# A change to a kernel

A Trainium2 kernel in raw Bass. Each change is traced through the code before it is run; then its result is given, and at the end why.

## The inputs

From the reference program:

~~~python
kernel_name = 'mk_prb_d1_jaxref_r4_eef77a'
_drawn_inputs = setup_inputs
def setup_inputs(seed: int=0):
    np.random.seed(seed)
    _w = jnp.asarray
    def _L0_attn_setup():
        import jax, jax.numpy as jnp
        import numpy as np
        B, T, D, H = (2, 512, 256, 16)
        DH = D // H
        ROPE_BASE = 10000.0
        def _rope(Xh, cos, sin):
            x0 = Xh[..., 0::2]
            x1 = Xh[..., 1::2]
            r0 = cos * x0 - sin * x1
            r1 = sin * x0 + cos * x1
            return jnp.stack((r0, r1), axis=-1).reshape(Xh.shape)
        key = jax.random.key(seed)
        ks = jax.random.split(key, 5)
        s = 1.0 / np.sqrt(D)
        return {'X': jax.random.normal(ks[0], (B, T, D), dtype=jnp.float32), 'W_q': jax.random.normal(ks[1], (D, D), dtype=jnp.float32) * s, 'W_k': jax.random.normal(ks[2], (D, D), dtype=jnp.float32) * s, 'W_v': jax.random.normal(ks[3], (D, D), dtype=jnp.float32) * s, 'W_o': jax.random.normal(ks[4], (D, D), dtype=jnp.float32) * s}
    _L0_attn_in = _L0_attn_setup()
    def _L0_ffn_setup():
        import jax, jax.numpy as jnp
        import numpy as np
        FP8_E4M3_MAX = 448.0
        def fake_quant_fp8(t):
            amax = jnp.max(jnp.abs(t))
            scale = FP8_E4M3_MAX / jnp.maximum(amax, 1e-12)
            q = (t * scale).astype(jnp.float8_e4m3fn).astype(jnp.float32)
            return q / scale
        key = jax.random.key(seed)
        k1, k2, k3 = jax.random.split(key, 3)
        d_in, d_out = (256, 256)
        x = jax.random.normal(k1, (4, 2048, d_in), dtype=jnp.float32)
        weight = jax.random.normal(k2, (d_out, d_in), dtype=jnp.float32) * (1.0 / np.sqrt(d_in))
        bias = jax.random.normal(k3, (d_out,), dtype=jnp.float32) * 0.01
        return {'x': x, 'weight': weight, 'bias': bias}
    _L0_ffn_in = _L0_ffn_setup()
    _d = {'L0_attn_X': _L0_attn_in['X'], 'L0_attn_W_q': _L0_attn_in['W_q'], 'L0_attn_W_k': _L0_attn_in['W_k'], 'L0_attn_W_v': _L0_attn_in['W_v'], 'L0_attn_W_o': _L0_attn_in['W_o'], 'L0_ffn_weight': _L0_ffn_in['weight'], 'L0_ffn_bias': _L0_ffn_in['bias']}
    _x0 = _d['L0_attn_X']
    _d['L0_attn_X'] = jax.random.normal(jax.random.fold_in(jax.random.key(seed), 1), (8, 512, 256), dtype=_x0.dtype)
    del _x0
    return _d
def setup_inputs(seed=0):
    import zlib
    import numpy as np
    out = dict(_drawn_inputs(seed))
    spreads = {}
    factors = {'L0_ffn_bias': 8.0}
    for name, (base, spread) in spreads.items():
        noise = np.random.default_rng([zlib.crc32(name.encode()), seed]).standard_normal(out[name].shape)
        drawn = base * np.exp(spread * noise) if base else spread * noise
        out[name] = jnp.asarray(drawn.astype(out[name].dtype))
    for name, factor in factors.items():
        out[name] = (out[name] * factor).astype(out[name].dtype)
    return out
~~~

## The kernel

This version passes the check below. Parts that the changes do not touch are left out, as marked.

~~~python
from contextlib import ExitStack
import numpy as np
import concourse.bass as bass
from concourse import mybir
F32 = mybir.dt.float32
BF16 = mybir.dt.bfloat16
F32R = mybir.dt.float32r
U32 = mybir.dt.uint32
ALU = mybir.AluOpType
ACT = mybir.ActivationFunctionType
AX = mybir.AxisListType
P = 128
NB, T, D = 8, 512, 256
H, DH = 16, 16
J = DH // 2
NQ = T // P
NC = D // P
HG = 4
NG = H // HG
SLOTS = 5 * NG
LEAD = 10
PAIR = 2 * T
SCALE = float(DH) ** -0.5
EPS = 1e-5
FP8_MAX = 448.0
NEG = -3.0e38
Q_PARTS = ((0, 1), (0, 1, 2), (0,))
K_PARTS = ((0, 1, 2), (0,), (0, 1))
ROWS = 6 * DH
VW = DH + 1
SHIFT = 2
MAX_BANKS = [[(0, 3, 0)], [(0, 0, 0), (0, 2, P)], [(1, 3, 0)], [(1, 0, 0), (1, 2, P)], [(0, 1, 0), (1, 1, 2 * P)]]
BANKS = H // 2 * len(MAX_BANKS)
ITEMS = H * NQ
ITEMS_UP_TO = [sum(len(MAX_BANKS[i % len(MAX_BANKS)]) for i in range(f + 1)) for f in range(BANKS)]
assert BANKS == 2 * SLOTS and ITEMS_UP_TO[-1] == ITEMS
OFFSETS = {("v", 0): 0, ("mt", 1): 1, ("v", 1): 2, ("o", 0): 23, ("o", 1): 24, ("o", 2): 25, ("mt", 2): 6, ("o", 3): 26,
           ("at", 0): 26, ("at", 1): 27, ("fin", 0): 28, ("at", 2): 29, ("fin", 1): 30, ("qk", 0): -30, ("mt", 3): 11,
           ("at", 3): 31, ("fin", 2): 32, ("qk", 1): -28, ("qk", 2): -26, ("fin", 3): 34, ("qk", 3): -24, ("mt", 0): -4}
SPREAD = [(17, "spread", 0, 0), (18, "spread", 0, 1)]
def schedule():
    order = {key: i for i, key in enumerate(OFFSETS)}
    items = [(SLOTS * n + off, order[kind, k], kind, n, k) for (kind, k), off in OFFSETS.items() for n in range(NB)
             if (kind, n) != ("qk", 0)]
    items += [(slot, len(order), kind, n, k) for slot, kind, n, k in SPREAD]
    return [(slot, kind, n, k) for slot, _, kind, n, k in sorted(items)]
SHARED = schedule()
SHARED_BANK = {item[1:]: i % 2 for i, item in enumerate(SHARED)}
FIRST_SLOT, END_SLOT = -LEAD, SLOTS * NB + 16
HALVES = 2 * SLOTS
ST_BANK = [i % 2 for i in range(HALVES)]
ST_BEFORE = [i - 2 for i in range(HALVES)]
def shared_at(slot, *kinds):
    return [item[1:] for item in SHARED if item[0] == slot and item[1] in kinds]
def exponent_slot(slot):
    n, s = divmod(slot, SLOTS)
    return (n, s) if 0 <= n < NB else None
def maximum_slot(slot):
    return exponent_slot(slot + LEAD)
def batch_at(slot, offset, first=0):
    n, rest = divmod(slot - offset, SLOTS)
    return n if rest == 0 and first <= n < NB else None
def quant_slot(n):
    return 23 if n == 0 else SLOTS * n + 16
def quant_at(slot, step):
    return [n for n in range(NB) if quant_slot(n) + step == slot]
def wait_past(eng, sem, count):
    if not (isinstance(count, int) and count <= 0):
        eng.wait_ge(sem, count)
def unit_parts(u, half):
    if u < 2:
        return [(2 * u + half, 0, 0)]
    if u < 4:
        return [(2 * (u - 2) + half, 3, 0), (2 * (u - 2) + half, 1, P)]
    return [(2 * half + i, 2, 2 * P * i) for i in range(2)]
def attention_ffn_block(nc, x, wq, wk, wv, wo, wf, bias, cos, sin, out):
    with ExitStack() as ctx:
        def sb(name, shape, dt=F32):
            return ctx.enter_context(nc.sbuf_tensor(name, shape, dt))
        def pb(name, shape):
            return ctx.enter_context(nc.psum_tensor(name, shape, F32))
        def sem(name):
            return ctx.enter_context(nc.semaphore(name))
# ... lines 84 to 90 left out
        ident = sb("ident", [P, P])
        ones2 = sb("ones2", [2, P])
        causal = sb("causal", [P, T], BF16)
        xnT = sb("xnT", [P, NB, NC, T])
        q_st = sb("q_st", [P, 2, H, T], BF16)
        k_st = sb("k_st", [P, 2, H, T], BF16)
# ... lines 97 to 102 left out
        parts = sb("parts", [P, 2, 3, 2, T], BF16)
        scratch = sb("scratch", [P, 3, T], BF16)
        rowmax = sb("rowmax", [P, ITEMS])
        shift = sb("shift", [ITEMS // NG, SHIFT, P], BF16)
# ... lines 107 to 129 left out
        def x_of(n):
            return xnT[:, n].rearrange("p c (u d) -> p (c u) d", d=D)
# ... lines 132 to 138 left out
        shared = {item: m_ps[bank] for item, bank in SHARED_BANK.items()}
        first_ps = m_ps + s_ps[0:2]
        turn_ps = (st_ps[0], o_ps)
        qk_dram = nc.dram_tensor("qk_parts", [2, 2, 3, 2, J, H, T], BF16, kind="Internal").ap()
        shift_dram = nc.dram_tensor("shift_rows", [2, SHIFT, ITEMS // NG, P], BF16, kind="Internal").ap()
        w_qk_in = sem("w_qk_in")
        w_in = sem("w_in")
        x_in = [sem(f"x_in{n}") for n in range(NB)]
        res_in = sem("res_in")
        parts_out = sem("parts_out")
        stack_in = [sem(f"stack_in{g}") for g in range(NG)]
        shift_out = [sem(f"shift_out{i}") for i in range(2)]
        shift_in = [sem(f"shift_in{i}") for i in range(2)]
        y_out = sem("y_out")
        consts = sem("consts")
        ln_stat = sem("ln_stat")
        ln_agg = sem("ln_agg")
        ln_ve = sem("ln_ve")
        ln_rstd = sem("ln_rstd")
        xn_done = sem("xn_done")
        xn_turned = sem("xn_turned")
        xnT_copied = sem("xnT_copied")
        amax_done = sem("amax_done")
        wquant = sem("wquant")
# ... lines 163 to 168 left out
        wo_scaled = sem("wo_scaled")
        st_full = sem("st_full")
        s_full = sem("s_full")
        full = {k: sem(f"{k}_full") for k in ("qk", "v", "o", "at", "fin", "mt", "spread")}
        pv_done = sem("pv_done")
        exp_done = sem("exp_done")
        max_done = sem("max_done")
# ... lines 176 to 181 left out
        fin_done = sem("fin_done")
        shift_hi = sem("shift_hi")
        shift_done = sem("shift_done")
# ... lines 185 to 188 left out
        rotated = [sem(f"rotated{w}") for w in range(2)]
        hi_done = [sem(f"hi_done{w}") for w in range(2)]
        rem_done = [sem(f"rem_done{w}") for w in range(2)]
        mid_done = [sem(f"mid_done{w}") for w in range(2)]
        low_done = [sem(f"low_done{w}") for w in range(2)]
# ... lines 194 to 197 left out
        xq_done = sem("xq_done")
        res_done = sem("res_done")
        reader = {"qk": (roped, 4), "v": (v_copied, 2), "o": (normed, 4), "at": (at_copied, 4),
                  "fin": (fin_done, 4), "mt": (shift_done, 4)}
        def rotated_in(n, w):
            return heads[:, 0:2, :] if (n, w) == (0, 1) else rot[:, :, :]
        def rotate(eng, n, w):
            eng.wait_ge(roped, 4 * n + 2 * w + 2)
            if n > 0:
                eng.wait_ge(low_done[1 - w], n + w)
            if (n, w) == (1, 0):
                eng.wait_ge(low_done[0], 1)
            dst = rotated_in(n, w)
            eng.tensor_tensor(dst[:, 0, :], prod[:, 0, :], prod[:, 2, :], ALU.subtract).then_inc(rotated[w], 1)
            eng.tensor_tensor(dst[:, 1, :], prod[:, 1, :], prod[:, 3, :], ALU.add).then_inc(rotated[w], 1)
        def remainder(eng, n, w):
            eng.wait_ge(rotated[w], 2 * n + 2)
            eng.wait_ge(hi_done[w], n + 1)
            buf = rotated_in(n, w)
            eng.tensor_tensor(buf, buf, parts[:, w, 0], ALU.subtract).then_inc(rem_done[w], 1)
        def low(eng, n, w):
            eng.wait_ge(mid_done[w], n + 1)
            eng.tensor_tensor(parts[:, w, 2], rotated_in(n, w), parts[:, w, 1], ALU.subtract).then_inc(low_done[w], 1)
        block = ctx.enter_context(nc.Block())
        @block.sync
        def _(eng):
            def load_x(n):
                eng.dma_start(x_of(n), x[n].rearrange("(n p) d -> p n d", p=P)).then_inc(x_in[n], 16)
            def qk_view(par, which):
                return qk_dram[par, which].rearrange("t r j h n -> (j h) (t r) n")
            def query_stacks(n):
                eng.wait_ge(low_done[0], n + 1)
                eng.dma_start(qk_view(n % 2, 0),
                              parts[:, 0].rearrange("p t r n -> p (t r) n")).then_inc(parts_out, 16)
                eng.wait_ge(parts_out, 32 * n + 16)
                for g in range(2):
                    read_stack(n, g, "q")
            def key_stacks(n):
                eng.wait_ge(low_done[1], n + 1)
                eng.dma_start(qk_view(n % 2, 1),
                              parts[:, 1].rearrange("p t r n -> p (t r) n")).then_inc(parts_out, 16)
                eng.wait_ge(parts_out, 32 * n + 32)
                for g in range(NG):
                    read_stack(n, g, "k")
                    if g >= 2:
                        read_stack(n, g, "q")
            def read_stack(n, g, which):
                if n >= 2:
                    eng.wait_ge(st_full, HALVES * (n - 2) + 10 * (g + 1))
                h0 = g * HG
                par = n % 2
                dst, runs, w = (q_st, Q_PARTS, 0) if which == "q" else (k_st, K_PARTS, 1)
                src = qk_dram[par, w].rearrange("t r j h n -> (t r j) h n")
                row = 0
                for run_ in runs:
                    rows = DH * len(run_)
                    eng.dma_start(dst[row:row + rows, par, h0:h0 + HG, :],
                                  src[DH * run_[0]:DH * run_[0] + rows, h0:h0 + HG, :]).then_inc(stack_in[g], 16)
                    row += rows
            def shift_rows(n, g):
                c = NG * n + g
                eng.wait_ge(shift_done, c + 1)
                eng.dma_start(shift_dram[c % 2].rearrange("t a n -> a t n"), shift[:, :, :])\
                   .then_inc(shift_out[c % 2], 16)
                eng.wait_ge(shift_out[c % 2], 16 * (c // 2 + 1))
                eng.dma_start(q_st[ROWS:ROWS + SHIFT, n % 2, g * HG:(g + 1) * HG, :],
                              shift_dram[c % 2].rearrange("t a n -> t (a n)").rearrange(
                                  "t (h n) -> t h n", h=HG)).then_inc(shift_in[c % 2], 16)
            def load_residual(n):
                wait_past(eng, y_out, 16 * n)
                eng.dma_start(x_res[:, :, :], x[n].rearrange("(n p) d -> p n d", p=P)).then_inc(res_in, 16)
            def store(n):
                to = out[n].rearrange("(n p) d -> p n d", p=P)
                if n < NB - 1:
                    eng.wait_ge(fin_done, 4 * n + 4)
                    eng.dma_start(to, x_res[:, :, :]).then_inc(y_out, 16)
                else:
                    for qb in range(NQ):
                        eng.wait_ge(fin_done, 4 * n + qb + 1)
                        eng.dma_start(to[:, qb, :], x_res[:, qb, :]).then_inc(y_out, 16)
# ... lines 278 to 284 left out
            for dst, src in ((wf_sb, wf), (wv_sb[:, :, :], wv), (wo_sb[:, :, :], wo)):
                eng.dma_start(dst, src.rearrange("(c p) n -> p c n", p=P)).then_inc(w_in, 16)
            eng.dma_start(bias_sb[:, :], bias.partition_broadcast(P)).then_inc(w_in, 16)
            query_stacks(0)
            key_stacks(0)
            for slot in range(FIRST_SLOT, END_SLOT):
                for off, g in ((-3, 0), (2, 1), (7, 2), (12, 3)):
                    n = batch_at(slot, off)
                    if n is not None:
                        shift_rows(n, g)
                n = batch_at(slot, -22, 1)
                if n is not None:
                    query_stacks(n)
                n = batch_at(slot, -17, 1)
                if n is not None:
                    key_stacks(n)
                n = batch_at(slot, 37 - SLOTS)
                if n is not None and n > 0:
                    store(n - 1)
# ... lines 304 to 309 left out
        def _(eng):
# ... lines 311 to 319 left out
            def invert(n):
                p = n % 2
                eng.wait_ge(ln_ve, 2 * n + 2)
                wait_past(eng, xn_done, NQ * (n - 1))
                eng.tensor_tensor(rstd[:, p, :], ve[:, p, :], half[:, :], ALU.pow).then_inc(ln_rstd, 1)
                eng.wait_ge(ln_rstd, 2 * n + 1)
                eng.tensor_tensor(shift_x[:, p, :], nmean[:, p, :], rstd[:, p, :], ALU.mult).then_inc(ln_rstd, 1)
            def fill_ones(par):
                eng.memset(k_st[ROWS:ROWS + SHIFT, par, :, :].rearrange("p h t -> p (h t)").bitcast(F32),
                           float(np.array([0x3F803F80], np.uint32).view(np.float32)[0])).then_inc(consts, 1)
            def split_weights(w):
                parts_of, raw = ((w_parts[0], wq_sb), (w_parts[1], wk_sb))[w]
                eng.wait_ge(w_high, w + 1)
                eng.tensor_tensor(parts_of[:, 1], raw, parts_of[:, 0].bitcast(F32), ALU.subtract).then_inc(w_split, 1)
            def split_x(n):
                eng.wait_ge(x_high, n)
                wait_past(eng, full["qk"], 4 * n if n > 1 else 0)
                eng.tensor_tensor(x_parts[:, 1], xnT[:, n], x_parts[:, 0].bitcast(F32), ALU.subtract)\
                   .then_inc(x_split, 1)
            def mask(n, s):
                u = s % 5
                if u < 2:
                    ap, pat = prob[u].rearrange("p (h q) -> p h q", h=2)[:, :, 0:P], [[0, 2], [1, P]]
                elif u < 4:
                    ap = prob[u].rearrange("p (h q) -> p h q", h=2)[:, :, 0:2 * P]
                    pat = [[0, 2], [0, 2], [1, P]]
                else:
                    ap, pat = prob[u].rearrange("p (h q) -> p h q", h=4)[:, :, 0:P], [[0, 4], [1, P]]
                eng.wait_ge(exp_done, HALVES * n + 2 * (s + 1))
                eng.sem_inc(mask_begun)
                eng.affine_select(out=ap, in_=ap, compare_op=ALU.is_ge, fill=0.0, base=0,
                                  pattern=pat, channel_multiplier=-1).then_inc(masked, 1)
# ... lines 352 to 355 left out
            fill_ones(0)
            eng.wait_ge(consts, 7)
            remainder(eng, 0, 0)
            invert(2)
            low(eng, 0, 0)
            split_weights(0)
            split_weights(1)
            split_x(1)
            for n in range(3, 7):
                invert(n)
            eng.memset(v_sb[:, :, :, :], 1.0).then_inc(consts, 1)
            eng.wait_ge(consts, 8)
            fill_ones(1)
            eng.wait_ge(consts, 9)
            for slot in range(FIRST_SLOT, END_SLOT):
# ... lines 371 to 373 left out
                    split_x(n)
                if at is not None:
                    mask(*at)
                if slot == -8:
                    invert(7)
                for off, step, w in ((-27, rotate, 0), (-25, remainder, 0), (-23, low, 0),
                                     (-22, rotate, 1), (-20, remainder, 1), (-18, low, 1)):
                    n = batch_at(slot, off, 1)
# ... lines 382 to 404 left out
        def _(eng):
            def statistics(n):
                p = n % 2
                eng.wait_ge(x_in[n], 16)
                for t in range(NQ):
                    eng.bn_stats(stats[:, p, t, :], x_of(n)[:, t, :]).then_inc(ln_stat, 1)
                eng.wait_ge(ln_stat, NQ * (n + 1))
                eng.sem_inc(agg_begun)
                for t in range(NQ):
                    eng.bn_aggr(mv_b[:, p, t, :], stats[:, p, t, :]).then_inc(ln_agg, 1)
                eng.wait_ge(ln_agg, NQ * (n + 1))
                wait_past(eng, ln_rstd, 2 * (n - 1))
                eng.tensor_scalar(ve[:, p, :], mv_b[:, p, :, 1], EPS, None, ALU.add).then_inc(ln_ve, 1)
                eng.tensor_scalar(nmean[:, p, :], mv_b[:, p, :, 0], -1.0, None, ALU.mult).then_inc(ln_ve, 1)
            def largest(n):
                eng.wait_ge(xnT_copied, 2 * (n + 1))
                eng.tensor_reduce(amax[:, n:n + 1], x_of(n), AX.XY, ALU.max,
                                  apply_absolute_value=True).then_inc(amax_done, 1)
            def rope(n, k, bank):
                r, w = k % 2, k // 2
                eng.wait_ge(full["qk"], 4 * n + k + 1)
                if r == 0:
                    wait_past(eng, rotated[1 - w], 2 * (n + w))
                a, c = (prod[:, 0, :], prod[:, 1, :]) if r == 0 else (prod[:, 3, :], prod[:, 2, :])
                eng.tensor_tensor(a, bank[:, :], cos_sb[:, :], ALU.mult)
                eng.tensor_tensor(c, bank[:, :], sin_sb[:, :], ALU.mult).then_inc(roped, 1)
            def weight_step(s):
                nw = NC * D
                if s == 16:
                    eng.wait_ge(w_in, 16 * 4)
                    eng.tensor_reduce(amax[:, NB:NB + 1], wf_sb[:, :, :], AX.XY, ALU.max,
                                      apply_absolute_value=True).then_inc(amax_done, 1)
                    eng.wait_ge(amax_done, NB + 1)
                    eng.tensor_reduce(amax2[:, 0:1], amax[:, 0:NB], AX.X, ALU.max).then_inc(amax_done, 1)
                    eng.tensor_copy(amax2[:, 1:2], amax[:, NB:NB + 1]).then_inc(amax_done, 1)
                if s == 17:
                    eng.wait_ge(full["spread"], 1)
                    eng.tensor_reduce(amax_r[:, :], shared["spread", 0, 0][0:2, 0:P], AX.X, ALU.max).then_inc(wquant, 1)
                    eng.wait_ge(consts, 6)
                    eng.wait_ge(wquant, 1)
                    eng.tensor_scalar(amax_d[:, :], ident[0:2, 0:2], amax_r[:, 0:1], None, ALU.mult)\
                       .then_inc(wquant, 1)
                if s == 18:
                    eng.wait_ge(full["spread"], 2)
                    eng.tensor_scalar(amax_b[:, :], shared["spread", 0, 1][:, 0:2], 1e-12, None, ALU.max)\
                       .then_inc(wquant, 1)
                    eng.wait_ge(wquant, 3)
                    eng.reciprocal(inv[:, :], amax_b[:, :]).then_inc(wquant, 1)
                    eng.tensor_scalar(unscale[:, :], amax_b[:, :], 1.0 / FP8_MAX, None, ALU.mult).then_inc(wquant, 1)
                    eng.wait_ge(wquant, 5)
                    eng.tensor_scalar(scale[:, :], inv[:, :], FP8_MAX, None, ALU.mult).then_inc(wquant, 1)
                    eng.tensor_tensor(both[:, :], unscale[:, 0:1], unscale[:, 1:2], ALU.mult).then_inc(wquant, 1)
                if s == 20:
                    eng.wait_ge(wf_scaled, 1)
                    eng.tensor_scalar(qe[:, 0:nw].bitcast(U32), qv[:, 0:nw].bitcast(U32), 0x7F800000, None,
                                      ALU.bitwise_and).then_inc(qw_exp, 1)
                    eng.wait_ge(qw_exp, 1)
                    eng.tensor_scalar(qe[:, 0:nw], qe[:, 0:nw], 2.0 ** -6, 1.5 * 2.0 ** 20, ALU.max, ALU.mult)\
                       .then_inc(wquant, 1)
            def row_max(n, f):
                pair, m = divmod(f, len(MAX_BANKS))
                at = BANKS * n + f
                eng.wait_ge(s_full, at + 1)
                if f % (BANKS // NG) == 0 and n > 0:
                    eng.wait_ge(full["mt"], NG * (n - 1) + f // (BANKS // NG) + 1)
                eng.sem_inc(max_begun)
                for h, qb, col in MAX_BANKS[m]:
                    e = (2 * pair + h) * NQ + qb
                    w = P * (qb + 1)
                    eng.tensor_tensor_reduce(scratch[:, at % 3, col:col + w], s_ps[at % 3][:, col:col + w],
                                             causal[:, T - w:T], 1.0, NEG, ALU.add, ALU.max,
                                             rowmax[:, e:e + 1]).then_inc(max_done, 1)
# ... lines 477 to 493 left out
            def split_max(n, g, bank):
                c = NG * n + g
                rows = ITEMS // NG
                eng.wait_ge(full["mt"], c + 1)
                if c > 0:
                    eng.wait_ge(shift_out[(c - 1) % 2], 16 * ((c - 1) // 2 + 1))
                eng.tensor_scalar(shift[:, 0, :], bank[0:rows, 0:P], -1.0, None, ALU.mult).then_inc(shift_hi, 1)
                eng.wait_ge(shift_hi, c + 1)
                eng.scalar_tensor_tensor(out=shift[:, 1, :], in0=bank[0:rows, 0:P], scalar=-1.0,
                                         in1=shift[:, 0, :], op0=ALU.mult, op1=ALU.subtract)\
                   .then_inc(shift_done, 1)
# ... lines 505 to 510 left out
            rope(0, 2, first_ps[2])
            rope(0, 3, first_ps[3])
            rotate(eng, 0, 1)
            statistics(2)
            remainder(eng, 0, 1)
            statistics(3)
            low(eng, 0, 1)
            for n in range(4, 7):
                statistics(n)
            for slot in range(FIRST_SLOT, END_SLOT):
                at = maximum_slot(slot)
                if at is not None:
                    n, s = at
                    row_max(n, 2 * s)
                    row_max(n, 2 * s + 1)
                if slot == -9:
                    statistics(7)
                if slot in range(1, 2 * NB, 2):
                    largest(slot // 2)
                weight_step(slot)
# ... lines 531 to 540 left out
        def _(eng):
            def normalise(n):
                p = n % 2
                eng.wait_ge(ln_rstd, 2 * n + 2)
                for t in range(NQ):
                    eng.activation(x_of(n)[:, t, :], x_of(n)[:, t, :], ACT.Identity, bias=shift_x[:, p, t:t + 1],
                                   scale=rstd[:, p, t:t + 1]).then_inc(xn_done, 1)
            def copy_turned(n):
                eng.wait_ge(xn_turned, 2 * n + 2)
                for c in range(NC):
                    eng.copy(xnT[:, n, c, :], turn_ps[c][:, :]).then_inc(xnT_copied, 1)
            def high(n, w):
                eng.wait_ge(rotated[w], 2 * n + 2)
                wait_past(eng, parts_out, 32 * n)
                eng.copy(parts[:, w, 0], rotated_in(n, w)).then_inc(hi_done[w], 1)
            def middle(n, w):
                eng.wait_ge(rem_done[w], n + 1)
                eng.copy(parts[:, w, 1], rotated_in(n, w)).then_inc(mid_done[w], 1)
            def high_x(n):
                wait_past(eng, full["qk"], 4 * n if n > 1 else 0)
                eng.copy(x_parts[:, 0], xnT[:, n]).then_inc(x_high, 1)
            def exp(n, s):
                g, u = divmod(s, 5)
                if n > 0 or g > 0:
                    eng.wait_ge(pv_done, 12 * n + 3 * (g - 1) + (1, 1, 2, 2, 3)[u])
                for half in range(2):
                    eng.wait_ge(st_full, 2 * (SLOTS * n + s) + half + 1)
                    eng.activation(prob[u][:, half * T:(half + 1) * T], st_ps[ST_BANK[2 * s + half]][:, :],
                                   ACT.Exp, scale=SCALE).then_inc(exp_done, 1)
            def copy_v(n, i, bank):
                eng.wait_ge(full["v"], 2 * n + i + 1)
                if i == 0:
                    wait_past(eng, pv_done, 12 * n)
                eng.copy(v_sb[:, 2 * i:2 * i + 2, :, 0:DH],
                         bank[:, :].rearrange("p (k h w) -> p k h w", k=2, h=H)).then_inc(v_copied, 1)
            def copy_heads(n, g):
                eng.wait_ge(pv_done, 12 * n + 3 * (g + 1))
                if g == 0:
                    wait_past(eng, full["o"], 4 * n)
                eng.copy(heads[:, g, :], o_ps[:, :]).then_inc(heads_copied, 1)
            def copy_at(n, qb, bank):
                eng.wait_ge(full["at"], 4 * n + qb + 1)
                wait_past(eng, full["fin"], 4 * n + max(qb - 1, 0))
                eng.copy(attnT[:, qb % 2, :, :], bank[:, 0:D].rearrange("p (c n) -> p c n", c=NC))\
                   .then_inc(at_copied, 1)
# ... lines 586 to 594 left out
            for parts_of, raw in zip(w_parts, (wq_sb, wk_sb)):
                eng.copy(parts_of[:, 0], raw).then_inc(w_high, 1)
            high_x(1)
            normalise(2)
            copy_turned(2)
            for slot in range(FIRST_SLOT, END_SLOT):
                if slot == 0:
                    eng.wait_ge(w_split, 2)
# ... lines 603 to 606 left out
                at = exponent_slot(slot)
                if at is not None:
                    exp(*at)
                if slot in range(-10, -5):
                    normalise(slot + 13)
                if slot in range(-9, -4):
                    copy_turned(slot + 12)
                if slot == 19:
                    eng.wait_ge(wquant, 7)
                    eng.mul(qv[:, 0:nw], wf_sb[:, :, :].rearrange("p c n -> p (c n)"), scale[:, 1:2])\
# ... lines 617 to 628 left out
                    copy_heads(n, NG - 1)
                for n, i in [(n, i) for _, n, i in shared_at(slot - 1, "v")]:
                    copy_v(n, i, shared["v", n, i])
                for n, qb in [(n, qb) for _, n, qb in shared_at(slot, "at")]:
                    copy_at(n, qb, shared["at", n, qb])
                for g in range(NG - 1):
                    n = batch_at(slot, 5 * g + 7)
# ... lines 636 to 641 left out
        @block.tensor
        def _(eng):
            eng.wait_ge(consts, 6)
            def turn_rows(n):
                eng.wait_ge(xn_done, NQ * (n + 1))
                wait_past(eng, xnT_copied, 2 * n)
                for c in range(NC):
                    for t in range(NQ):
                        mm = eng.transpose(turn_ps[c][:, t * P:(t + 1) * P],
                                           x_of(n)[:, t, c * P:(c + 1) * P], ident[:, :])
                    mm.then_inc(xn_turned, 1)
            def project_whole(k):
                if k == 0:
                    eng.wait_ge(w_qk_in, 16 * 4)
                    eng.wait_ge(xnT_copied, 2)
                w = (wq_sb, wk_sb)[k // 2]
                for c in range(NC):
                    mm = eng.matmul(first_ps[k][:, :], w[:, c, k % 2, :], xnT[:, 0, c, :],
                                    start=(c == 0), stop=(c == NC - 1))
                mm.then_inc(full["qk"], 1)
# ... lines 662 to 669 left out
            def scores(n, s, between):
                g, u = divmod(s, 5)
                if u == 0:
                    c = NG * n + g
                    eng.wait_ge(shift_in[c % 2], 16 * (c // 2 + 1))
                for half in range(2):
                    i = 2 * s + half
                    wait_past(eng, exp_done, HALVES * n + ST_BEFORE[i] + 1)
# ... lines 678 to 684 left out
                        between()
            def scores_for_max(n, f):
                pair, m = divmod(f, len(MAX_BANKS))
                if f % (BANKS // NG) == 0:
                    g = f // (BANKS // NG)
                    eng.wait_ge(stack_in[g], 16 * 6 * (n + 1))
                wait_past(eng, max_done, ITEMS * n + (ITEMS_UP_TO[f - 3] if f >= 3 else ITEMS_UP_TO[f - 3] - ITEMS))
                bank = s_ps[(BANKS * n + f) % 3]
                for i, qb, col in MAX_BANKS[m]:
                    h = 2 * pair + i
                    mm = eng.matmul(bank[:, col:col + (qb + 1) * P],
                                    q_st[0:ROWS, n % 2, h, qb * P:(qb + 1) * P],
                                    k_st[0:ROWS, n % 2, h, 0:(qb + 1) * P], start=True, stop=True)
                mm.then_inc(s_full, 1)
            def project_v(n, i, bank):
                for t in range(2):
                    for c in range(NC):
                        mm = eng.matmul(bank[:, t * D:(t + 1) * D], xnT[:, n, c, (2 * i + t) * P:(2 * i + t + 1) * P],
                                        wv_sb[:, c, :], start=(c == 0), stop=(c == NC - 1))
                return mm
# ... lines 705 to 729 left out
            def turn_max(n, g, bank):
                per = ITEMS // NG
                eng.wait_ge(max_done, ITEMS * n + per * (g + 1))
                return eng.transpose(bank[0:per, 0:P], rowmax[:, per * g:per * (g + 1)], ident[:, :])
# ... lines 734 to 756 left out
            def bank_free(item):
                kind, n, k = item
                at = [i[1:] for i in SHARED].index(item)
                if at >= 2:
                    kind, n, k = SHARED[at - 2][1:]
                    if kind == "spread":
                        eng.wait_ge(wquant, 1 + 2 * k)
                    else:
                        done, per = reader[kind]
                        eng.wait_ge(done, per * n + k + 1)
                else:
                    eng.wait_ge(roped, at + 1)
            do = {"qk": project, "v": project_v, "o": turn_heads, "at": turn_attn, "fin": outputs,
                  "mt": turn_max, "spread": spread_maxima}
            turn_rows(0)
            project_whole(0)
            project_whole(1)
            turn_rows(1)
            project_whole(2)
            project_whole(3)
            turn_rows(2)
            for slot in range(FIRST_SLOT, END_SLOT):
                if slot == 0:
                    eng.wait_ge(xnT_copied, 2 * NB)
                    eng.wait_ge(consts, 9)
                    eng.wait_ge(w_in, 16 * 4)
                at, ahead = exponent_slot(slot), maximum_slot(slot)
                def first_maximum():
                    if ahead is not None:
                        scores_for_max(ahead[0], 2 * ahead[1])
# ... lines 787 to 789 left out
                    first_maximum()
                if ahead is not None:
                    scores_for_max(ahead[0], 2 * ahead[1] + 1)
                if slot in range(-9, -4):
                    turn_rows(slot + 12)
                for item in shared_at(slot, *do):
                    bank_free(item)
                    do[item[0]](item[1], item[2], shared[item]).then_inc(full[item[0]], 1)
# ... lines 798 to 806 left out
def kernel(L0_attn_X, L0_attn_W_q, L0_attn_W_k, L0_attn_W_v, L0_attn_W_o, L0_ffn_weight, L0_ffn_bias):
    import concourse.bacc as bacc
    from concourse.bass_utils import run_bass_kernel_spmd
    def turned(w):
        return np.ascontiguousarray(np.asarray(w).T)
    def pairs(w):
        return np.ascontiguousarray(np.asarray(w).reshape(H, J, 2, D).transpose(3, 2, 1, 0).reshape(D, 2, J * H))
# ... lines 814 to 821 left out
    args = [nc.dram_tensor(f"{k}_dram", a.shape, F32, kind="ExternalInput").ap() for k, a in arrays.items()]
    args.append(nc.dram_tensor("out_dram", (NB, T, D), F32, kind="ExternalOutput").ap())
# ... lines 824 to 827 left out
~~~

## The check

Each version is built for the chip and then run in the instruction-level simulator with its race detector on. The run must end, and the outputs must be finite and agree with the reference within bounds. A version can fail by a data race, a semaphore race, a deadlock, NaN or inf, wrong values, a read of memory that it has not written, or a refusal by the build. The simulator fills memory that was never written with NaN and refuses most reads of bytes that still belong to an earlier tile.

## Change 1, to the kernel above

~~~diff
--- before.py
+++ after.py
@@ -24,8 +24,9 @@
 EPS = 1e-5
 FP8_MAX = 448.0
 NEG = -3.0e38
-Q_PARTS = ((0, 1), (0, 1, 2), (0,))
-K_PARTS = ((0, 1, 2), (0,), (0, 1))
+Q_ENTRIES = (0, 1, 0, 1, 2, 0)
+K_ENTRIES = (0, 1, 2, 0, 0, 1)
+STACK = 16 * 2 * len(Q_ENTRIES)
 ROWS = 6 * DH
 VW = DH + 1
 SHIFT = 2
@@ -38,11 +39,13 @@
            ("at", 0): 26, ("at", 1): 27, ("fin", 0): 28, ("at", 2): 29, ("fin", 1): 30, ("qk", 0): -30, ("mt", 3): 11,
            ("at", 3): 31, ("fin", 2): 32, ("qk", 1): -28, ("qk", 2): -26, ("fin", 3): 34, ("qk", 3): -24, ("mt", 0): -4}
 SPREAD = [(17, "spread", 0, 0), (18, "spread", 0, 1)]
+LATE_NORM = {2: -8, 3: -6, 4: -4, 5: -2, 6: 3, 7: 7}
 def schedule():
     order = {key: i for i, key in enumerate(OFFSETS)}
     items = [(SLOTS * n + off, order[kind, k], kind, n, k) for (kind, k), off in OFFSETS.items() for n in range(NB)
              if (kind, n) != ("qk", 0)]
     items += [(slot, len(order), kind, n, k) for slot, kind, n, k in SPREAD]
+    items += [(slot, len(order), "ln", n, c) for n, slot in LATE_NORM.items() for c in range(NC)]
     return [(slot, kind, n, k) for slot, _, kind, n, k in sorted(items)]
 SHARED = schedule()
 SHARED_BANK = {item[1:]: i % 2 for i, item in enumerate(SHARED)}
@@ -139,15 +142,13 @@
         shared = {item: m_ps[bank] for item, bank in SHARED_BANK.items()}
         first_ps = m_ps + s_ps[0:2]
         turn_ps = (st_ps[0], o_ps)
-        qk_dram = nc.dram_tensor("qk_parts", [2, 2, 3, 2, J, H, T], BF16, kind="Internal").ap()
-        shift_dram = nc.dram_tensor("shift_rows", [2, SHIFT, ITEMS // NG, P], BF16, kind="Internal").ap()
+        def turned_in(n, c):
+            return turn_ps[c] if n < 2 else shared["ln", n, c]
         w_qk_in = sem("w_qk_in")
         w_in = sem("w_in")
         x_in = [sem(f"x_in{n}") for n in range(NB)]
         res_in = sem("res_in")
-        parts_out = sem("parts_out")
-        stack_in = [sem(f"stack_in{g}") for g in range(NG)]
-        shift_out = [sem(f"shift_out{i}") for i in range(2)]
+        stack_in = [sem(f"stack_in{w}") for w in range(2)]
         shift_in = [sem(f"shift_in{i}") for i in range(2)]
         y_out = sem("y_out")
         consts = sem("consts")
@@ -156,7 +157,6 @@
         ln_ve = sem("ln_ve")
         ln_rstd = sem("ln_rstd")
         xn_done = sem("xn_done")
-        xn_turned = sem("xn_turned")
         xnT_copied = sem("xnT_copied")
         amax_done = sem("amax_done")
         wquant = sem("wquant")
@@ -169,7 +169,7 @@
         wo_scaled = sem("wo_scaled")
         st_full = sem("st_full")
         s_full = sem("s_full")
-        full = {k: sem(f"{k}_full") for k in ("qk", "v", "o", "at", "fin", "mt", "spread")}
+        full = {k: sem(f"{k}_full") for k in ("qk", "v", "o", "at", "fin", "mt", "spread", "ln")}
         pv_done = sem("pv_done")
         exp_done = sem("exp_done")
         max_done = sem("max_done")
@@ -198,71 +198,54 @@
         xq_done = sem("xq_done")
         res_done = sem("res_done")
         reader = {"qk": (roped, 4), "v": (v_copied, 2), "o": (normed, 4), "at": (at_copied, 4),
-                  "fin": (fin_done, 4), "mt": (shift_done, 4)}
+                  "fin": (fin_done, 4), "mt": (shift_done, 4), "ln": (xnT_copied, 2)}
         def rotated_in(n, w):
             return heads[:, 0:2, :] if (n, w) == (0, 1) else rot[:, :, :]
+        def halves(n):
+            return [(0, 1), (1, 2)] if n == 0 else [(0, 2)]
         def rotate(eng, n, w):
             eng.wait_ge(roped, 4 * n + 2 * w + 2)
             if n > 0:
-                eng.wait_ge(low_done[1 - w], n + w)
+                eng.wait_ge(low_done[1 - w], 2 * (n + w))
             if (n, w) == (1, 0):
-                eng.wait_ge(low_done[0], 1)
+                eng.wait_ge(low_done[0], 2)
             dst = rotated_in(n, w)
             eng.tensor_tensor(dst[:, 0, :], prod[:, 0, :], prod[:, 2, :], ALU.subtract).then_inc(rotated[w], 1)
             eng.tensor_tensor(dst[:, 1, :], prod[:, 1, :], prod[:, 3, :], ALU.add).then_inc(rotated[w], 1)
         def remainder(eng, n, w):
-            eng.wait_ge(rotated[w], 2 * n + 2)
-            eng.wait_ge(hi_done[w], n + 1)
-            buf = rotated_in(n, w)
-            eng.tensor_tensor(buf, buf, parts[:, w, 0], ALU.subtract).then_inc(rem_done[w], 1)
+            for a, z in halves(n):
+                eng.wait_ge(rotated[w], 2 * n + z)
+                eng.wait_ge(hi_done[w], 2 * n + z)
+                buf = rotated_in(n, w)[:, a:z, :]
+                eng.tensor_tensor(buf, buf, parts[:, w, 0, a:z, :], ALU.subtract).then_inc(rem_done[w], z - a)
         def low(eng, n, w):
-            eng.wait_ge(mid_done[w], n + 1)
-            eng.tensor_tensor(parts[:, w, 2], rotated_in(n, w), parts[:, w, 1], ALU.subtract).then_inc(low_done[w], 1)
+            for a, z in halves(n):
+                eng.wait_ge(mid_done[w], 2 * n + z)
+                eng.tensor_tensor(parts[:, w, 2, a:z, :], rotated_in(n, w)[:, a:z, :], parts[:, w, 1, a:z, :],
+                                  ALU.subtract).then_inc(low_done[w], z - a)
         block = ctx.enter_context(nc.Block())
         @block.sync
         def _(eng):
             def load_x(n):
                 eng.dma_start(x_of(n), x[n].rearrange("(n p) d -> p n d", p=P)).then_inc(x_in[n], 16)
-            def qk_view(par, which):
-                return qk_dram[par, which].rearrange("t r j h n -> (j h) (t r) n")
-            def query_stacks(n):
-                eng.wait_ge(low_done[0], n + 1)
-                eng.dma_start(qk_view(n % 2, 0),
-                              parts[:, 0].rearrange("p t r n -> p (t r) n")).then_inc(parts_out, 16)
-                eng.wait_ge(parts_out, 32 * n + 16)
-                for g in range(2):
-                    read_stack(n, g, "q")
-            def key_stacks(n):
-                eng.wait_ge(low_done[1], n + 1)
-                eng.dma_start(qk_view(n % 2, 1),
-                              parts[:, 1].rearrange("p t r n -> p (t r) n")).then_inc(parts_out, 16)
-                eng.wait_ge(parts_out, 32 * n + 32)
-                for g in range(NG):
-                    read_stack(n, g, "k")
-                    if g >= 2:
-                        read_stack(n, g, "q")
-            def read_stack(n, g, which):
+            def stacks(n, w, terms=range(3)):
+                dst, entries = ((q_st, Q_ENTRIES), (k_st, K_ENTRIES))[w]
                 if n >= 2:
-                    eng.wait_ge(st_full, HALVES * (n - 2) + 10 * (g + 1))
-                h0 = g * HG
-                par = n % 2
-                dst, runs, w = (q_st, Q_PARTS, 0) if which == "q" else (k_st, K_PARTS, 1)
-                src = qk_dram[par, w].rearrange("t r j h n -> (t r j) h n")
-                row = 0
-                for run_ in runs:
-                    rows = DH * len(run_)
-                    eng.dma_start(dst[row:row + rows, par, h0:h0 + HG, :],
-                                  src[DH * run_[0]:DH * run_[0] + rows, h0:h0 + HG, :]).then_inc(stack_in[g], 16)
-                    row += rows
+                    eng.wait_ge(st_full, HALVES * (n - 1))
+                for term in terms:
+                    done = (hi_done, mid_done, low_done)[term][w]
+                    for r in range(2):
+                        eng.wait_ge(done, 2 * n + r + 1)
+                        for e in [e for e, t in enumerate(entries) if t == term]:
+                            row = (2 * e + r) * J
+                            eng.dma_start(dst[row:row + J, n % 2, :, :], parts[:, w, term, r, :])\
+                               .then_inc(stack_in[w], 16)
             def shift_rows(n, g):
                 c = NG * n + g
                 eng.wait_ge(shift_done, c + 1)
-                eng.dma_start(shift_dram[c % 2].rearrange("t a n -> a t n"), shift[:, :, :])\
-                   .then_inc(shift_out[c % 2], 16)
-                eng.wait_ge(shift_out[c % 2], 16 * (c // 2 + 1))
-                eng.dma_start(q_st[ROWS:ROWS + SHIFT, n % 2, g * HG:(g + 1) * HG, :],
-                              shift_dram[c % 2].rearrange("t a n -> t (a n)").rearrange(
-                                  "t (h n) -> t h n", h=HG)).then_inc(shift_in[c % 2], 16)
+                for t in range(SHIFT):
+                    eng.dma_start(q_st[ROWS + t:ROWS + t + 1, n % 2, g * HG:(g + 1) * HG, :],
+                                  shift[:, t, :]).then_inc(shift_in[c % 2], 16)
             def load_residual(n):
                 wait_past(eng, y_out, 16 * n)
                 eng.dma_start(x_res[:, :, :], x[n].rearrange("(n p) d -> p n d", p=P)).then_inc(res_in, 16)
@@ -285,19 +268,20 @@
             for dst, src in ((wf_sb, wf), (wv_sb[:, :, :], wv), (wo_sb[:, :, :], wo)):
                 eng.dma_start(dst, src.rearrange("(c p) n -> p c n", p=P)).then_inc(w_in, 16)
             eng.dma_start(bias_sb[:, :], bias.partition_broadcast(P)).then_inc(w_in, 16)
-            query_stacks(0)
-            key_stacks(0)
+            for term in range(3):
+                for w in range(2):
+                    stacks(0, w, (term,))
             for slot in range(FIRST_SLOT, END_SLOT):
                 for off, g in ((-3, 0), (2, 1), (7, 2), (12, 3)):
                     n = batch_at(slot, off)
                     if n is not None:
                         shift_rows(n, g)
-                n = batch_at(slot, -22, 1)
+                n = batch_at(slot, -20, 1)
                 if n is not None:
-                    query_stacks(n)
-                n = batch_at(slot, -17, 1)
+                    stacks(n, 0)
+                n = batch_at(slot, -18, 1)
                 if n is not None:
-                    key_stacks(n)
+                    stacks(n, 1)
                 n = batch_at(slot, 37 - SLOTS)
                 if n is not None and n > 0:
                     store(n - 1)
@@ -356,13 +340,11 @@
             fill_ones(0)
             eng.wait_ge(consts, 7)
             remainder(eng, 0, 0)
-            invert(2)
             low(eng, 0, 0)
             split_weights(0)
             split_weights(1)
             split_x(1)
-            for n in range(3, 7):
-                invert(n)
+            invert(2)
             eng.memset(v_sb[:, :, :, :], 1.0).then_inc(consts, 1)
             eng.wait_ge(consts, 8)
             fill_ones(1)
@@ -374,8 +356,9 @@
                     split_x(n)
                 if at is not None:
                     mask(*at)
-                if slot == -8:
-                    invert(7)
+                for n in range(3, NB):
+                    if slot == LATE_NORM[n] - 2:
+                        invert(n)
                 for off, step, w in ((-27, rotate, 0), (-25, remainder, 0), (-23, low, 0),
                                      (-22, rotate, 1), (-20, remainder, 1), (-18, low, 1)):
                     n = batch_at(slot, off, 1)
@@ -496,7 +479,7 @@
                 rows = ITEMS // NG
                 eng.wait_ge(full["mt"], c + 1)
                 if c > 0:
-                    eng.wait_ge(shift_out[(c - 1) % 2], 16 * ((c - 1) // 2 + 1))
+                    eng.wait_ge(shift_in[(c - 1) % 2], 32 * ((c - 1) // 2 + 1))
                 eng.tensor_scalar(shift[:, 0, :], bank[0:rows, 0:P], -1.0, None, ALU.mult).then_inc(shift_hi, 1)
                 eng.wait_ge(shift_hi, c + 1)
                 eng.scalar_tensor_tensor(out=shift[:, 1, :], in0=bank[0:rows, 0:P], scalar=-1.0,
@@ -511,20 +494,18 @@
             rope(0, 2, first_ps[2])
             rope(0, 3, first_ps[3])
             rotate(eng, 0, 1)
+            remainder(eng, 0, 1)
+            low(eng, 0, 1)
             statistics(2)
-            remainder(eng, 0, 1)
-            statistics(3)
-            low(eng, 0, 1)
-            for n in range(4, 7):
-                statistics(n)
             for slot in range(FIRST_SLOT, END_SLOT):
                 at = maximum_slot(slot)
                 if at is not None:
                     n, s = at
                     row_max(n, 2 * s)
                     row_max(n, 2 * s + 1)
-                if slot == -9:
-                    statistics(7)
+                for n in range(3, NB):
+                    if slot == LATE_NORM[n] - 3:
+                        statistics(n)
                 if slot in range(1, 2 * NB, 2):
                     largest(slot // 2)
                 weight_step(slot)
@@ -546,16 +527,18 @@
                     eng.activation(x_of(n)[:, t, :], x_of(n)[:, t, :], ACT.Identity, bias=shift_x[:, p, t:t + 1],
                                    scale=rstd[:, p, t:t + 1]).then_inc(xn_done, 1)
             def copy_turned(n):
-                eng.wait_ge(xn_turned, 2 * n + 2)
+                eng.wait_ge(full["ln"], 2 * n + 2)
                 for c in range(NC):
-                    eng.copy(xnT[:, n, c, :], turn_ps[c][:, :]).then_inc(xnT_copied, 1)
+                    eng.copy(xnT[:, n, c, :], turned_in(n, c)[:, :]).then_inc(xnT_copied, 1)
             def high(n, w):
-                eng.wait_ge(rotated[w], 2 * n + 2)
-                wait_past(eng, parts_out, 32 * n)
-                eng.copy(parts[:, w, 0], rotated_in(n, w)).then_inc(hi_done[w], 1)
+                wait_past(eng, stack_in[w], STACK * n)
+                for a, z in halves(n):
+                    eng.wait_ge(rotated[w], 2 * n + z)
+                    eng.copy(parts[:, w, 0, a:z, :], rotated_in(n, w)[:, a:z, :]).then_inc(hi_done[w], z - a)
             def middle(n, w):
-                eng.wait_ge(rem_done[w], n + 1)
-                eng.copy(parts[:, w, 1], rotated_in(n, w)).then_inc(mid_done[w], 1)
+                for a, z in halves(n):
+                    eng.wait_ge(rem_done[w], 2 * n + z)
+                    eng.copy(parts[:, w, 1, a:z, :], rotated_in(n, w)[:, a:z, :]).then_inc(mid_done[w], z - a)
             def high_x(n):
                 wait_past(eng, full["qk"], 4 * n if n > 1 else 0)
                 eng.copy(x_parts[:, 0], xnT[:, n]).then_inc(x_high, 1)
@@ -595,8 +578,6 @@
             for parts_of, raw in zip(w_parts, (wq_sb, wk_sb)):
                 eng.copy(parts_of[:, 0], raw).then_inc(w_high, 1)
             high_x(1)
-            normalise(2)
-            copy_turned(2)
             for slot in range(FIRST_SLOT, END_SLOT):
                 if slot == 0:
                     eng.wait_ge(w_split, 2)
@@ -607,10 +588,11 @@
                 at = exponent_slot(slot)
                 if at is not None:
                     exp(*at)
-                if slot in range(-10, -5):
-                    normalise(slot + 13)
-                if slot in range(-9, -4):
-                    copy_turned(slot + 12)
+                for n, at_slot in LATE_NORM.items():
+                    if slot == at_slot - 1:
+                        normalise(n)
+                    if slot == at_slot:
+                        copy_turned(n)
                 if slot == 19:
                     eng.wait_ge(wquant, 7)
                     eng.mul(qv[:, 0:nw], wf_sb[:, :, :].rearrange("p c n -> p (c n)"), scale[:, 1:2])\
@@ -642,14 +624,12 @@
         @block.tensor
         def _(eng):
             eng.wait_ge(consts, 6)
-            def turn_rows(n):
-                eng.wait_ge(xn_done, NQ * (n + 1))
-                wait_past(eng, xnT_copied, 2 * n)
-                for c in range(NC):
-                    for t in range(NQ):
-                        mm = eng.transpose(turn_ps[c][:, t * P:(t + 1) * P],
-                                           x_of(n)[:, t, c * P:(c + 1) * P], ident[:, :])
-                    mm.then_inc(xn_turned, 1)
+            def turn_rows(n, c, bank):
+                if c == 0:
+                    eng.wait_ge(xn_done, NQ * (n + 1))
+                for t in range(NQ):
+                    mm = eng.transpose(bank[:, t * P:(t + 1) * P], x_of(n)[:, t, c * P:(c + 1) * P], ident[:, :])
+                return mm
             def project_whole(k):
                 if k == 0:
                     eng.wait_ge(w_qk_in, 16 * 4)
@@ -671,7 +651,7 @@
                 g, u = divmod(s, 5)
                 if u == 0:
                     c = NG * n + g
-                    eng.wait_ge(shift_in[c % 2], 16 * (c // 2 + 1))
+                    eng.wait_ge(shift_in[c % 2], 32 * (c // 2 + 1))
                 for half in range(2):
                     i = 2 * s + half
                     wait_past(eng, exp_done, HALVES * n + ST_BEFORE[i] + 1)
@@ -685,9 +665,9 @@
                         between()
             def scores_for_max(n, f):
                 pair, m = divmod(f, len(MAX_BANKS))
-                if f % (BANKS // NG) == 0:
-                    g = f // (BANKS // NG)
-                    eng.wait_ge(stack_in[g], 16 * 6 * (n + 1))
+                if f == 0:
+                    eng.wait_ge(stack_in[0], STACK * (n + 1))
+                    eng.wait_ge(stack_in[1], STACK * (n + 1))
                 wait_past(eng, max_done, ITEMS * n + (ITEMS_UP_TO[f - 3] if f >= 3 else ITEMS_UP_TO[f - 3] - ITEMS))
                 bank = s_ps[(BANKS * n + f) % 3]
                 for i, qb, col in MAX_BANKS[m]:
@@ -697,6 +677,7 @@
                                     k_st[0:ROWS, n % 2, h, 0:(qb + 1) * P], start=True, stop=True)
                 mm.then_inc(s_full, 1)
             def project_v(n, i, bank):
+                eng.wait_ge(xnT_copied, 2 * n + 2)
                 for t in range(2):
                     for c in range(NC):
                         mm = eng.matmul(bank[:, t * D:(t + 1) * D], xnT[:, n, c, (2 * i + t) * P:(2 * i + t + 1) * P],
@@ -767,17 +748,17 @@
                 else:
                     eng.wait_ge(roped, at + 1)
             do = {"qk": project, "v": project_v, "o": turn_heads, "at": turn_attn, "fin": outputs,
-                  "mt": turn_max, "spread": spread_maxima}
-            turn_rows(0)
-            project_whole(0)
-            project_whole(1)
-            turn_rows(1)
-            project_whole(2)
-            project_whole(3)
-            turn_rows(2)
+                  "mt": turn_max, "spread": spread_maxima, "ln": turn_rows}
+            for c in range(NC):
+                turn_rows(0, c, turn_ps[c]).then_inc(full["ln"], 1)
+            for k in range(4):
+                project_whole(k)
+            for c in range(NC):
+                wait_past(eng, xnT_copied, c + 1)
+                turn_rows(1, c, turn_ps[c]).then_inc(full["ln"], 1)
             for slot in range(FIRST_SLOT, END_SLOT):
                 if slot == 0:
-                    eng.wait_ge(xnT_copied, 2 * NB)
+                    eng.wait_ge(xnT_copied, 4)
                     eng.wait_ge(consts, 9)
                     eng.wait_ge(w_in, 16 * 4)
                 at, ahead = exponent_slot(slot), maximum_slot(slot)
@@ -790,8 +771,6 @@
                     first_maximum()
                 if ahead is not None:
                     scores_for_max(ahead[0], 2 * ahead[1] + 1)
-                if slot in range(-9, -4):
-                    turn_rows(slot + 12)
                 for item in shared_at(slot, *do):
                     bank_free(item)
                     do[item[0]](item[1], item[2], shared[item]).then_inc(full[item[0]], 1)
~~~

### Trace

1. The hunks, in order.
   - Constants: `Q_ENTRIES`, `K_ENTRIES`, `STACK = 16*2*6 = 192`, `LATE_NORM`, and `"ln"` items added to `schedule()` on the two `m_ps` banks.
   - DRAM scratch and `parts_out`, `shift_out`, `xn_turned` removed; `stack_in` is now one per w; `full["ln"]` and `reader["ln"]` added.
   - `rotate`, `remainder`, `low`, `high`, `middle`: counts doubled, halves for n = 0.
   - Sync: `stacks` and `shift_rows` copy SBUF to SBUF.
   - GpSimd, Vector, Scalar: `invert`, `statistics`, `normalise`, `copy_turned` for batches 2 to 7 moved to slots relative to `LATE_NORM`.
   - Tensor: `turn_rows` per c into a shared bank; prologue reordered; slot 0 waits `xnT_copied` 4; `project_v` waits `2*n + 2`; `scores_for_max` waits both stacks.

2. Stack layout. Old rows came from `"t r j h n -> (t r j) h n"`, so entry e, half r, j sits at row 16e + 8r + j. New: `row = (2 * e + r) * J`. For e = 5, r = 1 the rows are 88 to 95, and `ROWS` is 96. The source partition is j*16 + h, and the destination [8, 16, 512] walks j, h, n: 65536 elements in the same order on both sides. Entry lists flatten the old runs exactly.

3. Stack counts. Each w issues 6 entries * 2 halves * 16 = 192 per batch, which equals `STACK`. Can batch 1 increments meet batch 0's wait? `high(1, w)` waits `stack_in[w]` 192 before producing `hi_done`, and `stacks(1, w)` starts with a wait on `hi_done` 3. All of batch 0's copies have therefore landed, so only the full total is ever tested.

4. Halves. n = 0 gives increments 1 and 1; n = 1 gives one of 2, reaching 4. `remainder` waits `2*n + z`: 1, 2, then 4. `rotate(1, 0)` waits `low_done[1]` 2; `rotate(1, 1)` waits `low_done[0]` 4. These are the old events at doubled counts.

5. Shift rows. Two DMAs of 16 per c, waited as `32 * (c // 2 + 1)`. `split_max(c)` waits for c-1's `shift_in` before overwriting `shift`, which replaces the `shift_out` wait. The source [16, 128] at fixed t fills 4 heads * 512 = 2048 elements of one row. Counts close.

6. Late normalisation inputs. `statistics(3)` at -9, `invert(3)` at -8, `normalise(3)` at -7, turn and copy at -6. `invert(3)` waits `xn_done` 8, which is `normalise(1)`, the previous user of that parity. `copy_turned` waits `2*n + 2`, so both transposes have read `x_of(n)` before `xnT[:, n]` is overwritten.

7. The sorted `SHARED` list, by hand: [0] qk(1,0) at -10; [1] qk(1,1), [2] ln(2,0), [3] ln(2,1) at -8; [4] qk(1,2), [5] ln(3,0), [6] ln(3,1) at -6; [7] qk(1,3), [8] mt(0,0), [9] ln(4,0), [10] ln(4,1) at -4; [11], [12] ln(5,·) at -2; [13] v(0,0) at 0; [14] mt(0,1) at 1; [15] v(0,1) at 2; [16] ln(6,0), [17] ln(6,1) at 3. No other item has a slot of 3 or less: qk for n = 2 begins at 10, and o for n = 0 at 23.

8. Does each `ln` item get its bank without a circle? `bank_free` waits for the reader of item at-2. [3] waits for `rope(1,1)` (`roped` 6), whose source is issued in the same slot. Where Vector calls `rope` in the loop is left out, so this one stays open. [5] needs `xnT_copied` 5 + 1 = 6, from `copy_turned(2)` at -8, which is earlier. [11] and [12] need `copy_turned(4)` at -4, earlier too.

9. Slot 3 on Tensor: [16] waits for mt(0,1), `shift_done` 2. Then [17] waits for [15], v(0,1): `eng.wait_ge(done, per * n + k + 1)` with `(v_copied, 2)` gives `v_copied` >= 2. `full["ln"]` stands at 12 after batches 0 to 5, 13 after [16], and becomes 14 only with [17].

10. Who brings `v_copied` to 2? Scalar runs `for n, i in [... shared_at(slot - 1, "v")]: copy_v(...)`. The item of slot 2 is copied in Scalar's slot 3. In that same loop body, before those lines, stands `for n, at_slot in LATE_NORM.items()` with `if slot == at_slot: copy_turned(n)`. `LATE_NORM[6]` is 3, so Scalar first executes `eng.wait_ge(full["ln"], 2 * n + 2)`, which is 14.

11. Can either side move? Scalar waits for 14; the 14th increment belongs to [17] on Tensor; [17] is behind `v_copied` 2; that needs `copy_v(0, 1)`, which is later in Scalar's own stream. The Trainium skill states that each engine has its own instruction stream and that engines meet only through semaphores, so nothing steps around the blocked wait. The lines left out between the two Scalar places cannot supply the copy, since v(0,1) is copied at the printed place. `v_copied` 1 came in slot 1 from v(0,0), so no spare count exists.

12. Remaining place: ln(7,·) at slot 7 are [19] and [20], behind [17] and [18] mt(0,2) of slot 6. The reader of [17] is `copy_turned(6)` and that of [18] is Vector, so no v copy stands there. Batch 7 alone would not close the circle.

13. Weighing. Stack copies, halves and shift counts close. Step 8's open point, if it failed, would be another stall. Step 11 is a cycle on every schedule: Tensor in slot 3 waits for `copy_v(0, 1)`, and Scalar in slot 3 waits for ln(6,1) ahead of it. No earlier certain fault was found, so the run is expected to stop there and never end.

Verdict before the run: it deadlocks (chance of passing: 4 in 100).

### Result

The version deadlocked.

~~~text
DeadlockException: Deadlock detected!
simulate(): machine quiescent with 18 timeline(s) still parked — deadlock:
  Core 0: ACT waits for PE, PE waits for ACT.
  Core 0: ACT is stuck at I-3260 (TensorCopy, kernel.py:532): ln_full (Sem141) is 13 and must be >= 14. PE I-4578 (Matmult, kernel.py:631) would add 1, but comes 3 instructions after I-4575, where PE is stuck; 2 more instructions would add
~~~

## Trying a fix

Step 11 found this circle. ACT I-3260 is `copy_turned(6)` needing `ln_full` 14 over 13; PE I-4575 is likely the `v_copied` 2 wait before ln(6,1). The slot must follow Scalar's `copy_v(0, 1)` in slot 3, so batch 6 takes slot 4.

~~~diff
--- before.py
+++ after.py
@@ -40,5 +40,5 @@
            ("at", 3): 31, ("fin", 2): 32, ("qk", 1): -28, ("qk", 2): -26, ("fin", 3): 34, ("qk", 3): -24, ("mt", 0): -4}
 SPREAD = [(17, "spread", 0, 0), (18, "spread", 0, 1)]
-LATE_NORM = {2: -8, 3: -6, 4: -4, 5: -2, 6: 3, 7: 7}
+LATE_NORM = {2: -8, 3: -6, 4: -4, 5: -2, 6: 4, 7: 7}
 def schedule():
     order = {key: i for i, key in enumerate(OFFSETS)}
~~~

`copy_v(0, 1)` now runs in Scalar's slot 3, before `copy_turned(6)` in slot 4. No other shared item has slot 4 or 5, so the `SHARED` order and its banks stay. Statistics, inversion and normalisation of batch 6 fall in slots 1, 2 and 3, and batch 7 still follows. The remaining risk is a later fault that the stall hid, such as an SBUF-to-SBUF copy race or an ordering in left-out lines. Chance of passing: 85 in 100.

The patched version passed the check.

The run confirms that copying batch 6 one slot later breaks the circle; the version was not run on a chip. The patch cures the fault and gives up only the choice of slot 3 for that batch. "The slot must follow" is too strong: `copy_turned(6)` could stay in slot 3 if it were issued after the printed `copy_v` loop. Naming I-4575's wait was a likely reading.

## Why change 1 failed

The rule comes from the code: a wait must not precede, on its own engine, an instruction on which its count depends through another engine. Before the change, `turn_rows` wrote `turn_ps`, outside the shared banks, so none of its transposes waited in `bank_free` for a v copy, and all of them were issued before slot 0.

A chip would hang too: the cycle is in the programmed waits, and the Trainium skill's page on debugging hangs lists unsatisfiable semaphore waits as a cause.

The trace in hindsight. Steps 9 to 11 decided it, and they hold.

Step 1 is false on one point, which the verdict does not use: `invert(2)` and `statistics(2)` stay ahead of the slot loop, and only for batches 3 to 7 are those two calls placed by `LATE_NORM`.

Step 8 left one doubt open, resting on left-out lines: whether the `rope` calls free the bank for ln(2,1). The result settles it for this run, because `ln_full` reached 13, past that item. Step 12, that batch 7 alone closes no circle, was not reached in the failing version; the patched version keeps batch 7 at slot 7 and passes. Steps 2 to 5, on stacks, halves and shift counts, concern lines that the patch leaves unchanged, and the patched version passes with them.

To carry over. When new work joins a rotation of shared banks, find for each new item the reader of the bank's previous user, and check that, where the engine which waits for the new item also issues that reader, it has already done so in its own order. Where another engine issues the reader, follow the waits in front of it back in the same way.
